# A change to a kernel

A Trainium2 kernel in Tile for eight cores. Each change is traced through the code before it is run; then its result is given, and at the end why.

## The inputs

From the reference program:

~~~python
kernel_name = 'mk_macaron_d1_jaxref_r8_aa2826'
_drawn_inputs = setup_float32
def setup_float32(seed: int=0):
    np.random.seed(seed)
    _w = jnp.asarray
    def _L0_attn_setup():
        import jax, jax.numpy as jnp
        import numpy as np
        from math import sqrt
        ROPE_BASE = 6000.0
        def _rope_tables(seq_len, rope_dim, dtype):
            inv_freq = 1.0 / ROPE_BASE ** (jnp.arange(0, rope_dim, 2, dtype=jnp.float32) / rope_dim)
            t = jnp.arange(seq_len, dtype=jnp.float32)
            freqs = jnp.outer(t, inv_freq)
            emb = jnp.concatenate([freqs, freqs], axis=-1)
            return (jnp.cos(emb).astype(dtype), jnp.sin(emb).astype(dtype))
        def _rotate_half(x):
            x1, x2 = jnp.split(x, 2, axis=-1)
            return jnp.concatenate([-x2, x1], axis=-1)
        key = jax.random.key(0)
        k1, k2, k3 = jax.random.split(key, 3)
        B, S, D = (2, 256, 128)
        H, DK = (16, 64)
        x = jax.random.normal(k1, (B, S, D), dtype=jnp.float32)
        W_qkv = jax.random.normal(k2, (3, H, DK, D), dtype=jnp.float32) * 0.02
        W_o = jax.random.normal(k3, (D, H * DK), dtype=jnp.float32) * 0.02
        return {'x': x, 'W_qkv': W_qkv, 'W_o': W_o}
    _L0_attn_in = _L0_attn_setup()
    def _L0_ffn_setup():
        import jax, jax.numpy as jnp
        import numpy as np
        B, S, D, H, DOUT, E, K = (4, 256, 128, 128, 128, 8, 2)
        key = jax.random.key(0)
        k1, k2, k3, k4 = jax.random.split(key, 4)
        x = jax.random.normal(k1, (B, S, D), dtype=jnp.float32)
        Wr = jax.random.normal(k2, (D, E), dtype=jnp.float32) * 0.02
        Wi = jax.random.normal(k3, (E, D, H), dtype=jnp.float32) * 0.02
        Wo = jax.random.normal(k4, (E, H, DOUT), dtype=jnp.float32) * 0.02
        return {'x': x, 'Wr': Wr, 'Wi': Wi, 'Wo': Wo}
    _L0_ffn_in = _L0_ffn_setup()
    _d = {'L0_attn_x': _L0_attn_in['x'], 'L0_attn_W_qkv': _L0_attn_in['W_qkv'], 'L0_attn_W_o': _L0_attn_in['W_o'], 'L0_ffn_Wr': _L0_ffn_in['Wr'], 'L0_ffn_Wi': _L0_ffn_in['Wi'], 'L0_ffn_Wo': _L0_ffn_in['Wo']}
    _x0 = _d['L0_attn_x']
    _d['L0_attn_x'] = jax.random.normal(jax.random.fold_in(jax.random.key(0), 1), (16, 512, 128), dtype=_x0.dtype)
    del _x0
    return _d
def setup_float32(seed=0):
    import zlib
    import numpy as np
    out = dict(_drawn_inputs(seed))
    spreads = {}
    factors = {'L0_attn_W_qkv': 3.395,
     'L0_attn_W_o': 3.444,
     'L0_ffn_Wr': 5.525,
     'L0_ffn_Wi': 4.832,
     'L0_ffn_Wo': 4.82}
    for name, (base, spread) in spreads.items():
        noise = np.random.default_rng([zlib.crc32(name.encode()), seed]).standard_normal(out[name].shape)
        drawn = base * np.exp(spread * noise) if base else spread * noise
        out[name] = jnp.asarray(drawn.astype(out[name].dtype))
    for name, factor in factors.items():
        out[name] = (out[name] * factor).astype(out[name].dtype)
    return out
def setup_inputs():
    return {k: jnp.asarray(v).astype(jnp.bfloat16) for k, v in setup_float32(0).items()}
~~~

## The kernel

This version passes the check below.

~~~python
import numpy as np
import concourse.bass as bass
import concourse.tile as tile
from concourse import mybir
BF = mybir.dt.bfloat16
F32 = mybir.dt.float32
ACTF = mybir.ActivationFunctionType
ALU = mybir.AluOpType
AX = mybir.AxisListType
S = 512
D = 128
H = 16
DK = 64
E = 8
B = 2
NU = 4
UT = 256
ROPE_BASE = 6000.0
NSTEP = (1, 2, 1, 3)
def input_shard_spec():
    return {"L0_attn_x": (("core_a", "core_b", "hbm"), None, None)}
def _rope_table():
    rope_dim = DK // 2
    inv_freq = 1.0 / ROPE_BASE ** (np.arange(0, rope_dim, 2, dtype=np.float32) / rope_dim)
    t = np.arange(S, dtype=np.float32)
    freqs = np.outer(t, inv_freq).astype(np.float32)
    emb = np.concatenate([freqs, freqs], axis=-1)
    cos, sin = np.cos(emb).T, np.sin(emb).T.copy()
    sin[: rope_dim // 2] *= -1.0
    cos4, sin4 = np.tile(cos, (4, 1)), np.tile(sin, (4, 1))
    tab = np.zeros((128, 2, 2, UT), np.float32)
    for hf in range(2):
        tab[:, hf, 0] = cos4[:, hf * UT : (hf + 1) * UT]
        tab[:, hf, 1] = sin4[:, hf * UT : (hf + 1) * UT]
    return tab.reshape(128, 4 * UT)
class K:
    def __init__(self, tc, ins, outs):
        self.tc, self.nc, self.ins, self.out = tc, tc.nc, ins, outs[0]
    def run(self):
        tc, nc = self.tc, self.nc
        nc.scalar.preload_act_table_set("natural_log_exp_and_others")
        with (
            tc.sbuf_pool(name="per", bufs=1) as per,
            tc.sbuf_pool(name="wk", bufs=2) as wk,
            tc.tile_pool(name="dr", bufs=1, space=bass.MemoryType.DRAM) as dr,
            tc.psum_pool(name="ps", bufs=2) as ps,
        ):
            self.per, self.wk, self.ps, self.dr = per, wk, ps, dr
            every = per.tile([128, NU, 8, 2 * D], BF, name="every")
            self.every = every
            with tc.collective(
                replica_groups=[list(range(8))],
                shared_outs=[every[:]],
                sems=NU,
            ) as cc:
                self.cc = cc
                self.loads()
                self.prologue()
                gens = [self.bg0(), self.bg1(), self.bg2(), self.bg3()]
                for u in range(NU):
                    g = gens[u]
                    for m in range(8):
                        self.Apair(u, m)
                        for _ in range(NSTEP[u]):
                            next(g, None)
                    for _ in g:
                        pass
                self.flushA()
                self.O(3)
                for _ in self.F2(3, fast=True):
                    pass
                self.send(3)
                for u in range(NU):
                    cc.wait_inc(cc.sems[u], 16, acquire=[every[:, u]])
            for u in range(NU):
                b, hf = u // 2, u % 2
                for t in range(2):
                    dst = self.out.rearrange(
                        "(r b) (h t p) d -> b h t p r d", b=B, h=2, t=2
                    )[b, hf, t]
                    eng = nc.sync if t == 0 else nc.scalar
                    eng.dma_start(out=dst, in_=every[:, u, :, t * D : (t + 1) * D])
    def prologue(self):
        ctx = self.ffn_head(F1=0)
        self.weights_ffn()
        self.ffn_router(ctx)
        self.products(ctx, 0, big=True)
        self.products(ctx, 1, big=True)
        self.ffn_sum(ctx, 0, 2)
        self.weights_qk(0)
        self.weights_qk(1)
        self.LT(0)
        self.products(ctx, 2, big=False, act=True)
        self.QK(0, 0, True)
        self.weights_v()
        self.VV(0)
        self.QK(0, 1, True)
        self.relayout(0, 0)
        self.ctx0 = ctx
    def bg0(self):
        self.QK(0, 2, True)
        yield
        self.QK(0, 3, True)
        self.relayout(0, 1)
        yield
        ctx = self.ctx0
        self.products(ctx, 3, big=False)
        self.ffn_sum(ctx, 2, 2)
        yield
        self.LT(1)
        yield
        self.QK(1, 0)
        yield
        self.VV(1)
        yield
        for g in range(1, 4):
            self.QK(1, g)
            if g % 2:
                self.relayout(1, g // 2)
            yield
    def bg1(self):
        ctx = self.ffn_head(F1=1)
        yield
        self.ffn_router(ctx)
        self.bcast_gates(ctx)
        self.weights_o()
        yield
        for t in range(4):
            self.gated(ctx, t)
            yield
            if t % 2:
                self.ffn_sum2(ctx, t - 1, 2)
                yield
        self.LT(2)
        yield
        self.QK(2, 0)
        yield
        self.VV(2)
        yield
        for g in range(1, 4):
            self.QK(2, g)
            if g % 2:
                self.relayout(2, g // 2)
            yield
    def bg2(self):
        self.LT(3)
        yield
        self.QK(3, 0)
        yield
        self.VV(3)
        yield
        for g in range(1, 4):
            self.QK(3, g)
            if g % 2:
                self.relayout(3, g // 2)
            yield
        self.O(0)
        yield
        self.O(1)
        yield
    def bg3(self):
        yield from self.F2(0)
        self.send(0)
        yield from self.F2(1)
        self.send(1)
        self.O(2)
        yield
        yield from self.F2(2)
        self.send(2)
    def w_ps(self, shape, dt=F32, name="w"):
        return self.ps.tile(shape, dt, name=name, tag="w", bufs=2)
    def s_ps(self, shape, dt=F32, name="sb"):
        return self.ps.tile(shape, dt, name=name, tag="s", bufs=2)
    def loads(self):
        nc, per, ins = self.nc, self.per, self.ins
        self.x = per.tile([128, B, 4, D], BF, name="x")
        xin = ins["L0_attn_x"].rearrange("b (t p) d -> p b t d", p=128)
        nc.sync.dma_start(out=self.x[:, 0], in_=xin[:, 0])
        self.wr = per.tile([128, E], BF, name="wr")
        nc.sync.dma_start(out=self.wr[:], in_=ins["L0_ffn_Wr"][:, :])
        self.wi = per.tile([128, E, D], BF, name="wi")
        nc.scalar.dma_start(out=self.wi[:], in_=ins["L0_ffn_Wi"].rearrange("e d h -> d e h"))
        self.wo = per.tile([128, E, D], BF, name="wo")
        nc.scalar.dma_start(out=self.wo[:], in_=ins["L0_ffn_Wo"].rearrange("e h d -> h e d"))
        self.wq_raw = per.tile([128, 24, D], BF, name="wq_raw")
        wq = ins["L0_attn_W_qkv"].rearrange("q (t a) k d -> (a k) (q t) d", a=2)
        for q in range(2):
            nc.sync.dma_start(out=self.wq_raw[:, q * 8 : q * 8 + 8], in_=wq[:, q * 8 : q * 8 + 8])
        tab = nc.inline_tensor(_rope_table(), "rope_c")
        self.tab = per.tile([128, 2, 2, UT], F32, name="tab")
        for hf in range(2):
            nc.sync.dma_start(
                out=self.tab[:, hf].rearrange("p b c -> p (b c)"),
                in_=tab[:, hf * 512 : hf * 512 + 512],
            )
            if hf == 0:
                nc.sync.dma_start(out=self.wq_raw[:, 16:24], in_=wq[:, 16:24])
        nc.sync.dma_start(out=self.x[:, 1], in_=xin[:, 1])
        self.wout_raw = per.tile([128, 8, D], BF, name="wout_raw")
        nc.sync.dma_start(
            out=self.wout_raw[:], in_=ins["L0_attn_W_o"].rearrange("d (c k) -> d c k", c=8)
        )
        self.identf = per.tile([128, 128], F32, name="identf")
        nc.gpsimd.memset(self.identf[:], 1.0)
        nc.gpsimd.affine_select(
            self.identf[:], self.identf[:], [[1, 128]], ALU.is_equal, 0.0, base=0, channel_multiplier=-1
        )
        self.ident = per.tile([128, 128], BF, name="ident")
        nc.vector.tensor_copy(self.ident[:], self.identf[:])
        self.cent = per.tile([128, 128], BF, name="cent")
        nc.vector.tensor_scalar(self.cent[:], self.identf[:], 1.0 / 128.0, None, ALU.subtract)
        self.x1 = [per.tile([128, 2, D], F32, name=f"x1_{u}") for u in range(NU)]
        self.x2 = [per.tile([128, 2, D], F32, name=f"x2_{u}") for u in range(NU)]
        self.eps = per.tile([128, 1], F32, name="eps")
        nc.vector.memset(self.eps[:], 1e-5)
        self.rep = per.tile([128, 4, 8], F32, name="rep")
        nc.gpsimd.memset(self.rep[:], 3.0e38)
        self.rot, self.nop = {}, {}
        self.F = [per.tile([128, 8, 2, UT], BF, name=f"F{u}") for u in range(NU)]
        self.Z = [
            [self.dr.tile([2, 128, 2, 2 * UT], BF, name=f"Z{u}_{k}") for k in range(2)]
            for u in range(NU)
        ]
        self.V = [per.tile([128, 2, H, DK + 1], BF, name=f"V{u}") for u in range(NU)]
        for u in range(NU):
            nc.gpsimd.memset(self.V[u][:, :, :, DK : DK + 1], 1.0)
        self.xT, self.ats, self.res, self.pend = {}, {}, {}, None
    def transpose8(self, src3, name):
        p = self.w_ps([128, 8, 128], BF, name=name)
        for i in range(8):
            self.nc.tensor.transpose(p[:, i], src3[:, i], self.ident[:])
        return p
    def weights_ffn(self):
        nc, per = self.nc, self.per
        p = self.s_ps([128, E, D], name="wiT_p")
        wiT = per.tile([128, E, D], BF, name="wiT")
        for e in range(E):
            nc.tensor.matmul(p[:, e], self.wi[:, e], self.cent[:], start=True, stop=True)
        nc.scalar.copy(wiT[:, 0:4], p[:, 0:4])
        nc.vector.tensor_copy(wiT[:, 4:8], p[:, 4:8])
        self.wall = per.tile([128, E, D], BF, name="wall")
        q = self.s_ps([128, E, D], name="wall_p")
        for e in range(E):
            nc.tensor.matmul(q[:, e], wiT[:, e], self.wo[:, e], start=True, stop=True)
        nc.scalar.copy(self.wall[:, 0:4], q[:, 0:4])
        nc.vector.tensor_copy(self.wall[:, 4:8], q[:, 4:8])
    def weights_router(self):
        nc, per = self.nc, self.per
        p = self.w_ps([128, E], name="wr_p")
        nc.tensor.matmul(p[:], self.cent[:], self.wr[:], start=True, stop=True)
        self.wrf = per.tile([128, E], F32, name="wrf")
        nc.vector.tensor_copy(self.wrf[:], p[:])
        self.wrh = per.tile([128, E], BF, name="wrh")
        nc.vector.tensor_copy(self.wrh[:], self.wrf[:])
        self.wrl = per.tile([128, E], BF, name="wrl")
        nc.vector.tensor_tensor(self.wrl[:], self.wrf[:], self.wrh[:], ALU.subtract)
    def weights_qk(self, q):
        nc, per = self.nc, self.per
        if q == 0:
            self.wN, self.wR, self.wP = [], [], []
        p = self.transpose8(self.wq_raw[:, q * 8 : q * 8 + 8], "wq_p")
        pv = p[:].rearrange("p t (a k) -> p (t a) k", a=2)
        wN = per.tile([128, H, 32], BF, name=f"wN{q}")
        wR = per.tile([128, H, 32], BF, name=f"wR{q}")
        wP = per.tile([128, H, 32], BF, name=f"wP{q}")
        nc.scalar.copy(wR[:], pv[:, :, 0:32])
        nc.scalar.copy(wP[:, :, 0:16], pv[:, :, 16:32])
        nc.scalar.copy(wP[:, :, 16:32], pv[:, :, 0:16])
        nc.scalar.copy(wN[:], pv[:, :, 32:64])
        self.wN.append(wN)
        self.wR.append(wR)
        self.wP.append(wP)
    def weights_v(self):
        p = self.transpose8(self.wq_raw[:, 16:24], "wv_p")
        self.wV = self.per.tile([128, H * DK], BF, name="wV")
        self.nc.scalar.copy(self.wV[:], p[:].rearrange("p t k -> p (t k)"))
    def weights_o(self):
        p = self.transpose8(self.wout_raw, "wout_p")
        self.wOT = self.per.tile([128, 8, D], BF, name="wOT")
        self.nc.scalar.copy(self.wOT[:], p[:])
    def stats(self, xt, nt):
        nc, wk = self.nc, self.wk
        st = wk.tile([128, 4, 6], F32, name="bnst")
        mv = wk.tile([128, 4, 2], F32, name="bnmv")
        rs = wk.tile([128, 4], F32, name="rs", bufs=4)
        for t in range(nt):
            nc.vector.bn_stats(st[:, t], xt[t])
        for t in range(nt):
            nc.vector.bn_aggr(mv[:, t], st[:, t])
        nc.scalar.activation(rs[:, 0:nt], mv[:, 0:nt, 1], ACTF.Ln, bias=self.eps[:])
        nc.scalar.activation(rs[:, 0:nt], rs[:, 0:nt], ACTF.Exp, scale=-0.5)
        return mv, rs
    def ffn_head(self, F1=None, F2=None):
        nc, wk = self.nc, self.wk
        c = {}
        if F1 is not None:
            nt, c["xin"] = 4, self.x[:, F1]
            c["xo"] = [self.x1[2 * F1][:], self.x1[2 * F1 + 1][:]]
            p = self.w_ps([128, nt, D], BF, name="xT_p")
            for t in range(nt):
                nc.tensor.transpose(p[:, t], c["xin"][:, t], self.ident[:])
            xTb = wk.tile([128, 4, D], BF, name="xTb")
            nc.scalar.copy(xTb[:, 0:nt], p[:])
            if F1 == 0:
                self.weights_router()
            lp = self.w_ps([128, nt, E], name="lg_p")
            for t in range(nt):
                nc.tensor.matmul(lp[:, t], xTb[:, t], self.wrh[:], start=True, stop=False)
                nc.tensor.matmul(lp[:, t], xTb[:, t], self.wrl[:], start=False, stop=True)
        else:
            nt, c["xin"] = 2, self.x2[F2][:]
            c["xo"] = [self.res[F2][:]]
            p = self.w_ps([128, nt, D], name="xTf_p")
            for t in range(nt):
                nc.tensor.transpose(p[:, t], c["xin"][:, t], self.identf[:])
            xTb = wk.tile([128, 4, D], BF, name="xTb")
            xTf = wk.tile([128, 2, D], F32, name="xTf")
            nc.scalar.copy(xTf[:], p[:])
            nc.gpsimd.tensor_copy(xTb[:, 0:nt], xTf[:])
            lp = self.w_ps([128, nt, E], name="lg_p")
            for t in range(nt):
                nc.tensor.matmul(lp[:, t], xTf[:, t], self.wrf[:], start=True, stop=True)
        c["mv"], c["rs"] = self.stats([c["xin"][:, t] for t in range(nt)], nt)
        lg = wk.tile([128, nt, E], F32, name=f"lg{nt}")
        nc.vector.tensor_copy(lg[:], lp[:])
        c.update(nt=nt, xTb=xTb, lg=lg, prods={})
        return c
    def ffn_router(self, c):
        nc, wk = self.nc, self.wk
        nt, lg, rs = c["nt"], c["lg"], c["rs"]
        mx = wk.tile([128, nt, 8], F32, name=f"mx{nt}")
        for t in range(nt):
            nc.vector.max(mx[:, t], lg[:, t])
        ex = wk.tile([128, nt, E], F32, name=f"ex{nt}")
        nc.vector.tensor_tensor(
            ex[:], lg[:], mx[:, :, 0:1].to_broadcast([128, nt, E]), ALU.subtract
        )
        nc.vector.tensor_tensor(
            ex[:], ex[:], rs[:, 0:nt].unsqueeze(2).to_broadcast([128, nt, E]), ALU.mult
        )
        nc.scalar.activation(ex[:], ex[:], ACTF.Exp)
        nc.vector.tensor_copy(self.rep[:, 0:nt, 0:2], mx[:, :, 0:2])
        lr = wk.tile([128, nt, E], F32, name=f"lr{nt}")
        for t in range(nt):
            nc.vector.match_replace(lr[:, t], self.rep[:, t], lg[:, t], -3.0e38)
        g = wk.tile([128, nt, E], F32, name=f"g{nt}")
        nc.vector.tensor_tensor(g[:], lg[:], lr[:], ALU.not_equal)
        nc.vector.tensor_tensor(g[:], g[:], ex[:], ALU.mult)
        sm = wk.tile([128, nt], F32, name=f"sm{nt}")
        nc.vector.reduce_sum(sm[:], ex[:], axis=AX.X)
        nc.vector.reciprocal(sm[:], sm[:])
        nc.vector.scalar_tensor_tensor(sm[:], sm[:], 0.5, rs[:, 0:nt], ALU.mult, ALU.mult)
        nc.vector.tensor_tensor(
            g[:], g[:], sm[:].unsqueeze(2).to_broadcast([128, nt, E]), ALU.mult
        )
        c["g"] = g
    def products(self, c, t, big, act=False):
        nc, wk = self.nc, self.wk
        g, xTb = c["g"], c["xTb"]
        nq = 1 if big else 2
        ne = E // nq
        outp = []
        for q in range(nq):
            y = self.s_ps([128, E, D], name="yb_p") if big else self.w_ps([128, 4, D], name="y_p")
            for z in range(ne // 4):
                e0 = q * 4 + z * 4
                nc.tensor.matmul(
                    y[:, z * 4 : z * 4 + 4].rearrange("p e d -> p (e d)"),
                    xTb[:, t],
                    self.wall[:, e0 : e0 + 4].rearrange("p e d -> p (e d)"),
                    start=True,
                    stop=True,
                )
            pr = wk.tile([128, ne, D], BF, name="yprod%d" % nq, bufs=4)
            if act:
                for e in range(ne):
                    nc.scalar.activation(
                        pr[:, e], y[:, e], ACTF.Copy, scale=g[:, t, q * ne + e : q * ne + e + 1]
                    )
            else:
                nc.vector.tensor_tensor(
                    pr[:],
                    y[:],
                    g[:, t, q * ne : q * ne + ne].unsqueeze(2).to_broadcast([128, ne, D]),
                    ALU.mult,
                )
            outp += [pr[:, e] for e in range(ne)]
        c["prods"][t] = outp
    def ffn_out(self, c, t0, n, o):
        xo = c["xo"][t0 // 2]
        self.nc.vector.tensor_tensor(xo[:, 0:n], c["xin"][:, t0 : t0 + n], o[:], ALU.add)
    def ffn_sum(self, c, t0, n):
        nc = self.nc
        o = self.w_ps([128, n, D], name="ffo_p")
        for t in range(n):
            for e in range(E):
                nc.tensor.matmul(
                    o[:, t], self.ident[:], c["prods"][t0 + t][e], start=e == 0, stop=e == E - 1
                )
        self.ffn_out(c, t0, n, o)
    def bcast_gates(self, c):
        nc, wk = self.nc, self.wk
        nt = c["nt"]
        p = self.w_ps([nt * E, 128], name="gT_p")
        nc.tensor.transpose(p[:], c["g"][:].rearrange("p t e -> p (t e)"), self.identf[:])
        gT = wk.tile([nt * E, 128], BF, name=f"gT{nt}")
        nc.scalar.copy(gT[:], p[:])
        gd = self.dr.tile([nt * E, 128], BF, name="gd%d" % self.nc.next_id())
        nc.sync.dma_start(out=gd[:], in_=gT[:])
        gb = wk.tile([128, nt * E, 128], BF, name=f"gb{nt}", bufs=1)
        nc.sync.dma_start(
            out=gb[:].rearrange("p a b -> p (a b)"),
            in_=gd[:].rearrange("a b -> (a b)").unsqueeze(0).to_broadcast([128, nt * E * 128]),
        )
        c["gb"] = gb
    def gated(self, c, t):
        nc, wk = self.nc, self.wk
        xg = wk.tile([128, E, 128], BF, name="xg", bufs=4)
        nc.vector.tensor_tensor(
            xg[:],
            c["xTb"][:, t].unsqueeze(1).to_broadcast([128, E, 128]),
            c["gb"][:, t * E : t * E + E],
            ALU.mult,
        )
        c["prods"][t] = xg
    def ffn_sum2(self, c, t0, n):
        nc = self.nc
        o = self.w_ps([128, n, D], name="ffo_p")
        for t in range(n):
            for e in range(E):
                nc.tensor.matmul(
                    o[:, t], c["prods"][t0 + t][:, e], self.wall[:, e], start=e == 0, stop=e == E - 1
                )
        self.ffn_out(c, t0, n, o)
    def F2(self, u, fast=False):
        self.res[u] = self.wk.tile([128, 2, D], BF, name="res")
        c = self.ffn_head(F2=u)
        yield
        self.ffn_router(c)
        if fast:
            self.products(c, 0, big=True)
            self.products(c, 1, big=True)
            self.ffn_sum(c, 0, 2)
            return
        self.bcast_gates(c)
        yield
        for t in range(2):
            self.gated(c, t)
            yield
        self.ffn_sum2(c, 0, 2)
        yield
    def LT(self, u):
        nc, wk = self.nc, self.wk
        xt = [self.x1[u][:, t] for t in range(2)]
        mv, rs = self.stats(xt, 2)
        xh = wk.tile([128, 2, D], BF, name="xhb")
        eng = nc.vector
        for t in range(2):
            eng.tensor_scalar(
                xh[:, t], xt[t], mv[:, t, 0:1], rs[:, t : t + 1], ALU.subtract, ALU.mult
            )
        p = self.w_ps([128, UT], BF, name="xbT_p")
        for t in range(2):
            nc.tensor.transpose(p[:, t * 128 : t * 128 + 128], xh[:, t], self.ident[:])
        self.xT[u] = wk.tile([128, UT], BF, name="xbT")
        nc.scalar.copy(self.xT[u][:], p[:])
    def QK(self, u, i, big=False):
        nc, wk = self.nc, self.wk
        xT = self.xT[u]
        if i == 0:
            pool, sfx = (self.per, "0") if u == 0 else (wk, "")
            self.rot[u] = pool.tile([128, 4, 2, UT], BF, name="rot" + sfx, bufs=1)
            self.nop[u] = pool.tile([128, 4, 2, UT], BF, name="nop" + sfx, bufs=1)
        c = slice(i * 4, i * 4 + 4)
        flat = lambda w: w[:, c].rearrange("p a b -> p (a b)")
        pr = wk.tile([128, 2, 2, UT], BF, name="qkprod", bufs=4)
        if big:
            rb = self.s_ps([128, 2, 2, UT], name="qrb_p")
        for q in range(2):
            r = rb[:, q] if big else self.w_ps([128, 2, UT], name="qr_p")
            nc.tensor.matmul(r[:, 0], flat(self.wR[q]), xT[:], start=True, stop=True)
            nc.tensor.matmul(r[:, 1], flat(self.wP[q]), xT[:], start=True, stop=True)
            if not big:
                nc.vector.tensor_tensor(pr[:, q], r[:], self.tab[:, u % 2], ALU.mult)
        if big:
            nc.vector.tensor_tensor(
                pr[:], rb[:], self.tab[:, u % 2].unsqueeze(1).to_broadcast([128, 2, 2, UT]), ALU.mult
            )
        nc.gpsimd.tensor_tensor(self.rot[u][:, i], pr[:, :, 0], pr[:, :, 1], ALU.add)
        n = self.w_ps([128, 2, UT], name="qn_p")
        for q in range(2):
            nc.tensor.matmul(n[:, q], flat(self.wN[q]), xT[:], start=True, stop=True)
        nc.scalar.copy(self.nop[u][:, i], n[:])
    def relayout(self, u, k):
        nc = self.nc
        z = self.Z[u][k]
        for rn, src in enumerate((self.rot[u], self.nop[u])):
            nc.sync.dma_start(
                out=z[:, :, rn].rearrange("g w c -> w g c"),
                in_=src[:, 2 * k : 2 * k + 2].rearrange("w g q c -> w g (q c)"),
            )
        nc.sync.dma_start(
            out=self.F[u][:, 4 * k : 4 * k + 4].rearrange("w m q c -> w m (q c)"),
            in_=z[:].rearrange("g (j w) r c -> (w r) (g j) c", j=2),
        )
    def VV(self, u):
        nc = self.nc
        for t in range(2):
            for q in range(2):
                v = self.w_ps([128, 8, DK], name="v_p")
                nc.tensor.matmul(
                    v[:].rearrange("p a b -> p (a b)"),
                    self.xT[u][:, t * 128 : t * 128 + 128],
                    self.wV[:, q * 512 : q * 512 + 512],
                    start=True,
                    stop=True,
                )
                nc.scalar.copy(self.V[u][:, t, q * 8 : q * 8 + 8, 0:DK], v[:])
    def Apair(self, u, m):
        nc, wk, ps = self.nc, self.wk, self.ps
        b, hf = u // 2, u % 2
        if m == 0:
            self.ats[u] = wk.tile([128, 2, H, DK], BF, name="at", bufs=3)
        blocks = []
        if hf == 1:
            blocks.append([(2 * b, 0, 0, 256, 0), (2 * b, 1, 0, 256, 256)])
        blocks.append([(u, 0, 0, 256, 0), (u, 1, 128, 128, 256)])
        pts = []
        i = m // 2
        for blk in blocks:
            w = blk[-1][3] + blk[-1][4]
            s = ps.tile([128, 2, 512], F32, name="s_p", tag="s", bufs=2)
            for ku, kt, q0, n, off in blk:
                if u > 0:
                    for a in range(2):
                        nc.tensor.matmul(
                            s[:, a, off : off + n],
                            self.F[ku][a * 64 : a * 64 + 64, m, 1, kt * 128 : kt * 128 + 128],
                            self.F[u][a * 64 : a * 64 + 64, m, 0, q0 : q0 + n],
                            start=True,
                            stop=True,
                        )
                    continue
                for src, st, sp in (("rot", True, False), ("nop", False, True)):
                    for a in range(2):
                        j = ((m % 2) * 2 + a) * 32
                        kk = getattr(self, src)[ku]
                        qq = getattr(self, src)[u]
                        nc.tensor.matmul(
                            s[:, a, off : off + n],
                            kk[j : j + 32, i, 1, kt * 128 : kt * 128 + 128],
                            qq[j : j + 32, i, 0, q0 : q0 + n],
                            start=st,
                            stop=sp,
                            tile_position=(j, 0),
                        )
            pt = wk.tile([128, 2, 512], BF, name="pt", bufs=6)
            nc.scalar.activation(pt[:, :, 0:w], s[:, :, 0:w], ACTF.Exp, scale=0.125)
            pts.append(pt)
        dg = pts[-1][:].rearrange("p a (c k) -> p a c k", c=2)[:, :, :, 0:128]
        nc.gpsimd.affine_select(
            dg, dg, [[0, 2], [0, 2], [1, 128]], ALU.is_ge, 0.0, base=0, channel_multiplier=-1
        )
        self.flushA()
        self.pend = (u, m, pts)
    def flushA(self):
        if self.pend is None:
            return
        nc, wk, ps = self.nc, self.wk, self.ps
        u, m, pts = self.pend
        self.pend = None
        b, hf = u // 2, u % 2
        o = ps.tile([128, 2, 2, DK + 1], F32, name="o_p", tag="o", bufs=2)
        for qt in range(2):
            for a in range(2):
                mm = []
                if hf == 1:
                    mm += [(2 * b, 0, pts[0][:, a, qt * 128 : qt * 128 + 128])]
                    mm += [(2 * b, 1, pts[0][:, a, 256 + qt * 128 : 256 + qt * 128 + 128])]
                mm += [(u, 0, pts[-1][:, a, qt * 128 : qt * 128 + 128])]
                if qt == 1:
                    mm += [(u, 1, pts[-1][:, a, 256:384])]
                for k, (ku, kt, l) in enumerate(mm):
                    nc.tensor.matmul(
                        o[:, qt, a], l, self.V[ku][:, kt, 2 * m + a], start=k == 0, stop=k == len(mm) - 1
                    )
        rc = wk.tile([128, 2, 2], F32, name="rc")
        nc.vector.reciprocal(rc[:], o[:, :, :, DK])
        nc.vector.tensor_tensor(
            self.ats[u][:, :, 2 * m : 2 * m + 2, :],
            o[:, :, :, 0:DK],
            rc[:].unsqueeze(3).to_broadcast([128, 2, 2, DK]),
            ALU.mult,
        )
    def O(self, u):
        nc, wk = self.nc, self.wk
        at = self.ats[u]
        aT = wk.tile([128, 8, UT], BF, name="aT")
        for g in range(2):
            p = self.w_ps([128, 4, UT], BF, name="aT_p")
            for c in range(4):
                for t in range(2):
                    m = g * 4 + c
                    nc.tensor.transpose(
                        p[:, c, t * 128 : t * 128 + 128],
                        at[:, t, 2 * m : 2 * m + 2].rearrange("p a k -> p (a k)"),
                        self.ident[:],
                    )
            if u == 3:
                nc.vector.tensor_copy(aT[:, g * 4 : g * 4 + 4], p[:])
            else:
                nc.scalar.copy(aT[:, g * 4 : g * 4 + 4], p[:])
        o = self.w_ps([128, 2, D], name="wo_p")
        for t in range(2):
            for c in range(8):
                nc.tensor.matmul(
                    o[:, t], aT[:, c, t * 128 : t * 128 + 128], self.wOT[:, c], start=c == 0, stop=c == 7
                )
        nc.vector.tensor_tensor(self.x2[u][:], self.x1[u][:], o[:], ALU.add)
    def send(self, u):
        self.cc.remote_dma_broadcast_einops(
            self.every[:, u],
            self.res[u][:].rearrange("p t d -> p (t d)"),
            remote_sem=self.cc.sems[u],
            repeat="R p f -> S p R f",
        )
def kernel(tc: tile.TileContext, ins: dict, outs: list) -> None:
    K(tc, ins, outs).run()
~~~

## The check

Each version is built for the chip and then run in the instruction-level simulator with its race detector on. The run must end, and the outputs must be finite and agree with the reference within bounds. A version can fail by a data race, a semaphore race, a deadlock, NaN or inf, wrong values, a read of memory that it has not written, or a refusal by the build. The simulator fills memory that was never written with NaN and refuses most reads of bytes that still belong to an earlier tile. Tile gives a tile its slot at its first write; tiles of one tag take their slots in the order in which the code first writes them, while other ready work may be reordered; a deadlock over slots is found when the kernel is built.

## Change 1, to the kernel above

~~~diff
--- before.py
+++ after.py
@@ -1,3 +1,4 @@
+import ml_dtypes
 import numpy as np
 import concourse.bass as bass
 import concourse.tile as tile
@@ -16,7 +17,6 @@
 NU = 4
 UT = 256
 ROPE_BASE = 6000.0
-NSTEP = (1, 2, 1, 3)
 def input_shard_spec():
     return {"L0_attn_x": (("core_a", "core_b", "hbm"), None, None)}
 def _rope_table():
@@ -28,7 +28,7 @@
     cos, sin = np.cos(emb).T, np.sin(emb).T.copy()
     sin[: rope_dim // 2] *= -1.0
     cos4, sin4 = np.tile(cos, (4, 1)), np.tile(sin, (4, 1))
-    tab = np.zeros((128, 2, 2, UT), np.float32)
+    tab = np.zeros((128, 2, 2, UT), ml_dtypes.bfloat16)
     for hf in range(2):
         tab[:, hf, 0] = cos4[:, hf * UT : (hf + 1) * UT]
         tab[:, hf, 1] = sin4[:, hf * UT : (hf + 1) * UT]
@@ -56,19 +56,20 @@
                 self.cc = cc
                 self.loads()
                 self.prologue()
-                gens = [self.bg0(), self.bg1(), self.bg2(), self.bg3()]
-                for u in range(NU):
-                    g = gens[u]
-                    for m in range(8):
-                        self.Apair(u, m)
-                        for _ in range(NSTEP[u]):
-                            next(g, None)
-                    for _ in g:
-                        pass
+                sched = self.schedule()
+                for n in range(32):
+                    self.Apair(n // 8, n % 8)
+                    for f, *a in sched.get(n, []):
+                        f(*a)
                 self.flushA()
-                self.O(3)
-                for _ in self.F2(3, fast=True):
-                    pass
+                self.OT(3, 3)
+                self.OM(3)
+                self.F2h(3)
+                self.router(("F2", 3))
+                c = self.ctx["F2", 3]
+                self.products(c, 0, big=True)
+                self.products(c, 1, big=True)
+                self.ffn_sum(c, 0, 2)
                 self.send(3)
                 for u in range(NU):
                     cc.wait_inc(cc.sems[u], 16, acquire=[every[:, u]])
@@ -81,92 +82,99 @@
                     eng = nc.sync if t == 0 else nc.scalar
                     eng.dma_start(out=dst, in_=every[:, u, :, t * D : (t + 1) * D])
     def prologue(self):
-        ctx = self.ffn_head(F1=0)
+        self.ctx = {}
+        self.F1h(0)
         self.weights_ffn()
-        self.ffn_router(ctx)
-        self.products(ctx, 0, big=True)
-        self.products(ctx, 1, big=True)
-        self.ffn_sum(ctx, 0, 2)
+        c = self.ctx["F1", 0]
+        self.ffn_router(c)
         self.weights_qk(0)
         self.weights_qk(1)
-        self.LT(0)
-        self.products(ctx, 2, big=False, act=True)
-        self.QK(0, 0, True)
+        self.products(c, 0, big=True)
+        self.products(c, 1, big=True, act=4)
+        self.ffn_sum(c, 0, 2)
+        self.LTs(0)
+        self.LTx(0)
+        self.QKa(0, 0, big=True)
+        self.QKn(0, 0)
+        self.products(c, 2, big=False, act=4)
         self.weights_v()
-        self.VV(0)
-        self.QK(0, 1, True)
-        self.relayout(0, 0)
-        self.ctx0 = ctx
-    def bg0(self):
-        self.QK(0, 2, True)
-        yield
-        self.QK(0, 3, True)
-        self.relayout(0, 1)
-        yield
-        ctx = self.ctx0
-        self.products(ctx, 3, big=False)
-        self.ffn_sum(ctx, 2, 2)
-        yield
-        self.LT(1)
-        yield
-        self.QK(1, 0)
-        yield
-        self.VV(1)
-        yield
-        for g in range(1, 4):
-            self.QK(1, g)
-            if g % 2:
-                self.relayout(1, g // 2)
-            yield
-    def bg1(self):
-        ctx = self.ffn_head(F1=1)
-        yield
-        self.ffn_router(ctx)
-        self.bcast_gates(ctx)
-        self.weights_o()
-        yield
-        for t in range(4):
-            self.gated(ctx, t)
-            yield
-            if t % 2:
-                self.ffn_sum2(ctx, t - 1, 2)
-                yield
-        self.LT(2)
-        yield
-        self.QK(2, 0)
-        yield
-        self.VV(2)
-        yield
-        for g in range(1, 4):
-            self.QK(2, g)
-            if g % 2:
-                self.relayout(2, g // 2)
-            yield
-    def bg2(self):
-        self.LT(3)
-        yield
-        self.QK(3, 0)
-        yield
-        self.VV(3)
-        yield
-        for g in range(1, 4):
-            self.QK(3, g)
-            if g % 2:
-                self.relayout(3, g // 2)
-            yield
-        self.O(0)
-        yield
-        self.O(1)
-        yield
-    def bg3(self):
-        yield from self.F2(0)
-        self.send(0)
-        yield from self.F2(1)
-        self.send(1)
-        self.O(2)
-        yield
-        yield from self.F2(2)
-        self.send(2)
+    def schedule(self):
+        QKa, QKn, V, relay = self.QKa, self.QKn, self.VV, self.relayout
+        c0 = self.ctx["F1", 0]
+        d = {}
+        def at(n, *steps):
+            d.setdefault(n, []).extend(steps)
+        def qk(n, u, g):
+            at(n, (QKa, u, g), (QKn, u, g))
+        def f1g(t):
+            self.gated(self.ctx["F1", 1], t)
+        def f1s(t):
+            self.ffn_sum2(self.ctx["F1", 1], t, 2)
+        def f2g(u):
+            for t in range(2):
+                self.gated(self.ctx["F2", u], t)
+        def f2s(u):
+            self.ffn_sum2(self.ctx["F2", u], 0, 2)
+            self.send(u)
+        at(0, (V, 0, 0), (V, 0, 1))
+        qk(0, 0, 1)
+        at(0, (relay, 0, 0))
+        qk(1, 0, 2)
+        at(1, (self.products, c0, 3, False))
+        at(2, (self.ffn_sum, c0, 2, 2), (self.LTs, 1))
+        qk(3, 0, 3)
+        at(3, (relay, 0, 1), (self.LTx, 1))
+        qk(4, 1, 0)
+        at(4, (V, 1, 0), (self.F1h, 1))
+        qk(5, 1, 1)
+        at(5, (relay, 1, 0), (V, 1, 1))
+        qk(6, 1, 2)
+        at(6, (self.router, ("F1", 1)))
+        qk(7, 1, 3)
+        at(7, (relay, 1, 1), (self.bcast, ("F1", 1)))
+        at(8, (self.weights_o,), (self.OT, 0, 0), (self.OT, 0, 1))
+        at(9, (self.OT, 0, 2), (self.OT, 0, 3))
+        at(10, (self.OM, 0), (f1g, 0), (f1g, 1))
+        at(11, (f1s, 0), (self.LTs, 2), (f1g, 2))
+        at(12, (self.LTx, 2), (f1g, 3), (f1s, 2))
+        qk(12, 2, 0)
+        at(13, (V, 2, 0), (self.LTs, 3))
+        qk(13, 2, 1)
+        at(13, (relay, 2, 0), (V, 2, 1))
+        qk(14, 2, 2)
+        at(14, (self.LTx, 3))
+        qk(15, 2, 3)
+        at(15, (relay, 2, 1))
+        at(16, (self.F2h, 0))
+        qk(16, 3, 0)
+        at(17, (self.router, ("F2", 0)), (self.bcast, ("F2", 0)), (V, 3, 0))
+        qk(18, 3, 1)
+        at(18, (relay, 3, 0), (V, 3, 1))
+        qk(19, 3, 2)
+        at(19, (self.OT, 1, 0), (self.OT, 1, 1))
+        qk(20, 3, 3)
+        at(20, (relay, 3, 1), (self.OT, 1, 2), (self.OT, 1, 3))
+        at(21, (self.OM, 1))
+        at(22, (f2g, 0))
+        at(23, (f2s, 0), (self.F2h, 1))
+        at(24, (self.router, ("F2", 1)), (self.bcast, ("F2", 1)), (self.OT, 2, 0))
+        at(25, (self.OT, 2, 1), (self.OT, 2, 2), (self.OT, 2, 3))
+        at(26, (self.OM, 2))
+        at(27, (f2g, 1), (self.F2h, 2))
+        at(28, (f2s, 1), (self.router, ("F2", 2)), (self.bcast, ("F2", 2)), (self.OT, 3, 0))
+        at(29, (self.OT, 3, 1))
+        at(30, (f2g, 2))
+        at(31, (f2s, 2), (self.OT, 3, 2))
+        return d
+    def F1h(self, b):
+        self.ctx["F1", b] = self.ffn_head(F1=b)
+    def F2h(self, u):
+        self.res[u] = self.wk.tile([128, 2, D], BF, name="res")
+        self.ctx["F2", u] = self.ffn_head(F2=u)
+    def router(self, key):
+        self.ffn_router(self.ctx[key])
+    def bcast(self, key):
+        self.bcast_gates(self.ctx[key])
     def w_ps(self, shape, dt=F32, name="w"):
         return self.ps.tile(shape, dt, name=name, tag="w", bufs=2)
     def s_ps(self, shape, dt=F32, name="sb"):
@@ -183,18 +191,13 @@
         self.wo = per.tile([128, E, D], BF, name="wo")
         nc.scalar.dma_start(out=self.wo[:], in_=ins["L0_ffn_Wo"].rearrange("e h d -> h e d"))
         self.wq_raw = per.tile([128, 24, D], BF, name="wq_raw")
-        wq = ins["L0_attn_W_qkv"].rearrange("q (t a) k d -> (a k) (q t) d", a=2)
+        wq = ins["L0_attn_W_qkv"].rearrange("q h (pl j) d -> (h pl) q j d", j=8)
         for q in range(2):
-            nc.sync.dma_start(out=self.wq_raw[:, q * 8 : q * 8 + 8], in_=wq[:, q * 8 : q * 8 + 8])
+            nc.sync.dma_start(out=self.wq_raw[:, q * 8 : q * 8 + 8], in_=wq[:, q])
         tab = nc.inline_tensor(_rope_table(), "rope_c")
-        self.tab = per.tile([128, 2, 2, UT], F32, name="tab")
-        for hf in range(2):
-            nc.sync.dma_start(
-                out=self.tab[:, hf].rearrange("p b c -> p (b c)"),
-                in_=tab[:, hf * 512 : hf * 512 + 512],
-            )
-            if hf == 0:
-                nc.sync.dma_start(out=self.wq_raw[:, 16:24], in_=wq[:, 16:24])
+        self.tab = per.tile([128, 2, 2, UT], BF, name="tab")
+        nc.sync.dma_start(out=self.tab[:].rearrange("p a b c -> p (a b c)"), in_=tab[:, :])
+        nc.sync.dma_start(out=self.wq_raw[:, 16:24], in_=wq[:, 2])
         nc.sync.dma_start(out=self.x[:, 1], in_=xin[:, 1])
         self.wout_raw = per.tile([128, 8, D], BF, name="wout_raw")
         nc.sync.dma_start(
@@ -211,6 +214,7 @@
         nc.vector.tensor_scalar(self.cent[:], self.identf[:], 1.0 / 128.0, None, ALU.subtract)
         self.x1 = [per.tile([128, 2, D], F32, name=f"x1_{u}") for u in range(NU)]
         self.x2 = [per.tile([128, 2, D], F32, name=f"x2_{u}") for u in range(NU)]
+        self.rcs = per.tile([128, NU, 8, 2, 2], F32, name="rcs")
         self.eps = per.tile([128, 1], F32, name="eps")
         nc.vector.memset(self.eps[:], 1e-5)
         self.rep = per.tile([128, 4, 8], F32, name="rep")
@@ -224,7 +228,7 @@
         self.V = [per.tile([128, 2, H, DK + 1], BF, name=f"V{u}") for u in range(NU)]
         for u in range(NU):
             nc.gpsimd.memset(self.V[u][:, :, :, DK : DK + 1], 1.0)
-        self.xT, self.ats, self.res, self.pend = {}, {}, {}, None
+        self.xT, self.xh, self.ats, self.aT, self.res, self.pend = {}, {}, {}, {}, {}, None
     def transpose8(self, src3, name):
         p = self.w_ps([128, 8, 128], BF, name=name)
         for i in range(8):
@@ -257,23 +261,20 @@
     def weights_qk(self, q):
         nc, per = self.nc, self.per
         if q == 0:
-            self.wN, self.wR, self.wP = [], [], []
+            self.wQ, self.wP = [], []
         p = self.transpose8(self.wq_raw[:, q * 8 : q * 8 + 8], "wq_p")
-        pv = p[:].rearrange("p t (a k) -> p (t a) k", a=2)
-        wN = per.tile([128, H, 32], BF, name=f"wN{q}")
-        wR = per.tile([128, H, 32], BF, name=f"wR{q}")
-        wP = per.tile([128, H, 32], BF, name=f"wP{q}")
-        nc.scalar.copy(wR[:], pv[:, :, 0:32])
-        nc.scalar.copy(wP[:, :, 0:16], pv[:, :, 16:32])
-        nc.scalar.copy(wP[:, :, 16:32], pv[:, :, 0:16])
-        nc.scalar.copy(wN[:], pv[:, :, 32:64])
-        self.wN.append(wN)
-        self.wR.append(wR)
+        w = per.tile([128, H, DK], BF, name=f"wQ{q}")
+        nc.scalar.copy(w[:].rearrange("d h (pl j) -> d j (h pl)", j=8), p[:])
+        wP = per.tile([128, H, 2, 16], BF, name=f"wP{q}")
+        wv = w[:].rearrange("d h (z k) -> d h z k", z=4)
+        for z in range(2):
+            nc.gpsimd.tensor_copy(wP[:, :, z], wv[:, :, 1 - z])
+        self.wQ.append(w)
         self.wP.append(wP)
     def weights_v(self):
         p = self.transpose8(self.wq_raw[:, 16:24], "wv_p")
         self.wV = self.per.tile([128, H * DK], BF, name="wV")
-        self.nc.scalar.copy(self.wV[:], p[:].rearrange("p t k -> p (t k)"))
+        self.nc.scalar.copy(self.wV[:].rearrange("d (p j) -> d j p", j=8), p[:])
     def weights_o(self):
         p = self.transpose8(self.wout_raw, "wout_p")
         self.wOT = self.per.tile([128, 8, D], BF, name="wOT")
@@ -354,7 +355,7 @@
             g[:], g[:], sm[:].unsqueeze(2).to_broadcast([128, nt, E]), ALU.mult
         )
         c["g"] = g
-    def products(self, c, t, big, act=False):
+    def products(self, c, t, big, act=0):
         nc, wk = self.nc, self.wk
         g, xTb = c["g"], c["xTb"]
         nq = 1 if big else 2
@@ -372,18 +373,17 @@
                     stop=True,
                 )
             pr = wk.tile([128, ne, D], BF, name="yprod%d" % nq, bufs=4)
-            if act:
-                for e in range(ne):
-                    nc.scalar.activation(
-                        pr[:, e], y[:, e], ACTF.Copy, scale=g[:, t, q * ne + e : q * ne + e + 1]
-                    )
-            else:
-                nc.vector.tensor_tensor(
-                    pr[:],
-                    y[:],
-                    g[:, t, q * ne : q * ne + ne].unsqueeze(2).to_broadcast([128, ne, D]),
-                    ALU.mult,
+            na = act // nq
+            for e in range(ne - na, ne):
+                nc.scalar.activation(
+                    pr[:, e], y[:, e], ACTF.Copy, scale=g[:, t, q * ne + e : q * ne + e + 1]
                 )
+            nc.vector.tensor_tensor(
+                pr[:, 0 : ne - na],
+                y[:, 0 : ne - na],
+                g[:, t, q * ne : q * ne + ne - na].unsqueeze(2).to_broadcast([128, ne - na, D]),
+                ALU.mult,
+            )
             outp += [pr[:, e] for e in range(ne)]
         c["prods"][t] = outp
     def ffn_out(self, c, t0, n, o):
@@ -432,65 +432,59 @@
                     o[:, t], c["prods"][t0 + t][:, e], self.wall[:, e], start=e == 0, stop=e == E - 1
                 )
         self.ffn_out(c, t0, n, o)
-    def F2(self, u, fast=False):
-        self.res[u] = self.wk.tile([128, 2, D], BF, name="res")
-        c = self.ffn_head(F2=u)
-        yield
-        self.ffn_router(c)
-        if fast:
-            self.products(c, 0, big=True)
-            self.products(c, 1, big=True)
-            self.ffn_sum(c, 0, 2)
-            return
-        self.bcast_gates(c)
-        yield
-        for t in range(2):
-            self.gated(c, t)
-            yield
-        self.ffn_sum2(c, 0, 2)
-        yield
-    def LT(self, u):
+    def LTs(self, u):
         nc, wk = self.nc, self.wk
         xt = [self.x1[u][:, t] for t in range(2)]
         mv, rs = self.stats(xt, 2)
         xh = wk.tile([128, 2, D], BF, name="xhb")
-        eng = nc.vector
         for t in range(2):
+            eng = nc.vector if u == 0 else nc.gpsimd
             eng.tensor_scalar(
                 xh[:, t], xt[t], mv[:, t, 0:1], rs[:, t : t + 1], ALU.subtract, ALU.mult
             )
+        self.xh[u] = xh
+    def LTx(self, u):
+        nc, wk = self.nc, self.wk
+        xh = self.xh[u]
         p = self.w_ps([128, UT], BF, name="xbT_p")
         for t in range(2):
             nc.tensor.transpose(p[:, t * 128 : t * 128 + 128], xh[:, t], self.ident[:])
         self.xT[u] = wk.tile([128, UT], BF, name="xbT")
         nc.scalar.copy(self.xT[u][:], p[:])
-    def QK(self, u, i, big=False):
+    def QKa(self, u, i, big=False):
         nc, wk = self.nc, self.wk
         xT = self.xT[u]
         if i == 0:
-            pool, sfx = (self.per, "0") if u == 0 else (wk, "")
-            self.rot[u] = pool.tile([128, 4, 2, UT], BF, name="rot" + sfx, bufs=1)
-            self.nop[u] = pool.tile([128, 4, 2, UT], BF, name="nop" + sfx, bufs=1)
-        c = slice(i * 4, i * 4 + 4)
-        flat = lambda w: w[:, c].rearrange("p a b -> p (a b)")
+            self.rot[u] = wk.tile([128, 4, 2, UT], BF, name="rot")
+            self.nop[u] = wk.tile([128, 4, 2, UT], BF, name="nop")
         pr = wk.tile([128, 2, 2, UT], BF, name="qkprod", bufs=4)
         if big:
             rb = self.s_ps([128, 2, 2, UT], name="qrb_p")
         for q in range(2):
             r = rb[:, q] if big else self.w_ps([128, 2, UT], name="qr_p")
-            nc.tensor.matmul(r[:, 0], flat(self.wR[q]), xT[:], start=True, stop=True)
-            nc.tensor.matmul(r[:, 1], flat(self.wP[q]), xT[:], start=True, stop=True)
+            nc.tensor.matmul(r[:, 0], self.wQ[q][:, i * 4 : i * 4 + 4, 0:32], xT[:], start=True, stop=True)
+            nc.tensor.matmul(
+                r[:, 1],
+                self.wP[q][:, i * 4 : i * 4 + 4].rearrange("p a z b -> p (a z b)"),
+                xT[:],
+                start=True,
+                stop=True,
+            )
             if not big:
                 nc.vector.tensor_tensor(pr[:, q], r[:], self.tab[:, u % 2], ALU.mult)
         if big:
             nc.vector.tensor_tensor(
                 pr[:], rb[:], self.tab[:, u % 2].unsqueeze(1).to_broadcast([128, 2, 2, UT]), ALU.mult
             )
-        nc.gpsimd.tensor_tensor(self.rot[u][:, i], pr[:, :, 0], pr[:, :, 1], ALU.add)
+        eng = nc.vector if big else nc.gpsimd
+        eng.tensor_tensor(self.rot[u][:, i], pr[:, :, 0], pr[:, :, 1], ALU.add)
+    def QKn(self, u, i):
         n = self.w_ps([128, 2, UT], name="qn_p")
         for q in range(2):
-            nc.tensor.matmul(n[:, q], flat(self.wN[q]), xT[:], start=True, stop=True)
-        nc.scalar.copy(self.nop[u][:, i], n[:])
+            self.nc.tensor.matmul(
+                n[:, q], self.wQ[q][:, i * 4 : i * 4 + 4, 32:64], self.xT[u][:], start=True, stop=True
+            )
+        self.nc.scalar.copy(self.nop[u][:, i], n[:])
     def relayout(self, u, k):
         nc = self.nc
         z = self.Z[u][k]
@@ -503,19 +497,18 @@
             out=self.F[u][:, 4 * k : 4 * k + 4].rearrange("w m q c -> w m (q c)"),
             in_=z[:].rearrange("g (j w) r c -> (w r) (g j) c", j=2),
         )
-    def VV(self, u):
+    def VV(self, u, t):
         nc = self.nc
-        for t in range(2):
-            for q in range(2):
-                v = self.w_ps([128, 8, DK], name="v_p")
-                nc.tensor.matmul(
-                    v[:].rearrange("p a b -> p (a b)"),
-                    self.xT[u][:, t * 128 : t * 128 + 128],
-                    self.wV[:, q * 512 : q * 512 + 512],
-                    start=True,
-                    stop=True,
-                )
-                nc.scalar.copy(self.V[u][:, t, q * 8 : q * 8 + 8, 0:DK], v[:])
+        for q in range(2):
+            v = self.w_ps([128, 8, DK], name="v_p")
+            nc.tensor.matmul(
+                v[:].rearrange("p a b -> p (a b)"),
+                self.xT[u][:, t * 128 : t * 128 + 128],
+                self.wV[:, q * 512 : q * 512 + 512],
+                start=True,
+                stop=True,
+            )
+            nc.scalar.copy(self.V[u][:, t, q * 8 : q * 8 + 8, 0:DK], v[:])
     def Apair(self, u, m):
         nc, wk, ps = self.nc, self.wk, self.ps
         b, hf = u // 2, u % 2
@@ -584,32 +577,31 @@
                     nc.tensor.matmul(
                         o[:, qt, a], l, self.V[ku][:, kt, 2 * m + a], start=k == 0, stop=k == len(mm) - 1
                     )
-        rc = wk.tile([128, 2, 2], F32, name="rc")
-        nc.vector.reciprocal(rc[:], o[:, :, :, DK])
+        rc = self.rcs[:, u, m]
+        nc.vector.reciprocal(rc, o[:, :, :, DK])
         nc.vector.tensor_tensor(
             self.ats[u][:, :, 2 * m : 2 * m + 2, :],
             o[:, :, :, 0:DK],
-            rc[:].unsqueeze(3).to_broadcast([128, 2, 2, DK]),
+            rc.unsqueeze(3).to_broadcast([128, 2, 2, DK]),
             ALU.mult,
         )
-    def O(self, u):
-        nc, wk = self.nc, self.wk
+    def OT(self, u, g):
+        nc = self.nc
         at = self.ats[u]
-        aT = wk.tile([128, 8, UT], BF, name="aT")
-        for g in range(2):
-            p = self.w_ps([128, 4, UT], BF, name="aT_p")
-            for c in range(4):
-                for t in range(2):
-                    m = g * 4 + c
-                    nc.tensor.transpose(
-                        p[:, c, t * 128 : t * 128 + 128],
-                        at[:, t, 2 * m : 2 * m + 2].rearrange("p a k -> p (a k)"),
-                        self.ident[:],
-                    )
-            if u == 3:
-                nc.vector.tensor_copy(aT[:, g * 4 : g * 4 + 4], p[:])
-            else:
-                nc.scalar.copy(aT[:, g * 4 : g * 4 + 4], p[:])
+        if g == 0:
+            self.aT[u] = self.wk.tile([128, 8, UT], BF, name="aT")
+        p = self.w_ps([128, 2, UT], BF, name="aT_p")
+        for c in range(2):
+            m = g * 2 + c
+            for t in range(2):
+                nc.tensor.transpose(
+                    p[:, c, t * 128 : t * 128 + 128],
+                    at[:, t, 2 * m : 2 * m + 2].rearrange("p a k -> p (a k)"),
+                    self.ident[:],
+                )
+        nc.vector.tensor_copy(self.aT[u][:, g * 2 : g * 2 + 2], p[:])
+    def OM(self, u):
+        nc, aT = self.nc, self.aT[u]
         o = self.w_ps([128, 2, D], name="wo_p")
         for t in range(2):
             for c in range(8):
~~~

### Trace

1. Hunks in diff order.
 - Rope table: now bfloat16, and loaded by one DMA into a BF `tab`.
 - `run`, `prologue`, `schedule`: a table of steps replaces the generators.
 - `loads`: `wq` is split as `(h pl) q j d`; `rcs` is a new `per` tile of 512 B.
 - `weights_qk` and `weights_v`: `wQ` replaces `wN` and `wR`, and GpSimd fills `wP`.
 - `products`: `act` becomes a count of blocks for ScalarE.
 - `LT` splits into `LTs`/`LTx`, `QK` into `QKa`/`QKn`, `O` into `OT`/`OM`. `VV` takes `t`.
 - `rot` and `nop` both move to `wk` with two slots.

2. Weight layout. W_qkv is (3,16,64,128). With j=8, pl runs over 8, so `(h pl)` has 128 values with stride 1024, one mergeable partition step. `wq_raw[:, q*8+j]` holds rows hp for residue j. After `transpose8`, p[d, j, h*8+pl] is the weight for k = pl*8+j. The copy goes to `w[:].rearrange("d h (pl j) -> d j (h pl)", j=8)`. There h steps 64 and pl steps 8 over 8 values, so they merge, and the element lands at w[d,h,pl*8+j]. `wV` with `"d (p j) -> d j p"` gives column hp*8+j = h*64+k. Both match the earlier column order.

3. `wP`: with z=4, `wv[:, :, 1]` is k 16..31 and `wv[:, :, 0]` is k 0..15. z=0 takes the first and z=1 the second, which is the old swap. Source and destination are SBUF, so GpSimd meets no PSUM operand. `w` is written by the ScalarE copy just before, a dependency Tile sees.

4. Is `self.wQ[q][:, i*4:i*4+4, 0:32]` a legal stationary operand? It is [128, 4, 32] with steps 64 and 1: dim 0 carries the partitions and the two later dims give 128 columns. The order is (head, k), as the flat `wR` had. The ISA operand has several step/count pairs, so the shape is encodable. Whether the builder insists on a flat 2-D weight cannot be seen. The output `r[:, 0]` is 256 fp32, and the pair of 256s fills one 2 KiB bank.

5. Table: float32 cos and sin are assigned into a bfloat16 array, then loaded into a BF tile, so the DMA makes no cast. `r[:]` is fp32 PSUM times BF SBUF into BF `pr`, with only one PSUM input on VectorE. `ffn_out` mixes the same dtypes for the batch inputs. The added error is a bf16 rounding of cos and sin, the size of the rounding of `pr` itself.

6. `products` counts. act=4, big: nq=1, na=4, so ScalarE does e 4..7 and VectorE 0..3; y is two banks and the split falls on the bank boundary. act=4, small: na=2, ScalarE e 2,3 and VectorE 0,1, both in one bank; Tile serializes a same-bank pair within a tensor. act=0: an empty loop and the full width. Every element of `pr` is written once.

7. Attention u=0. `Apair(0, m)` reads rot and nop at i=m//2. i=0 comes from the prologue; i=1 at n=0, needed at n=2; i=2 at n=1, needed at n=4; i=3 at n=3, needed at n=6. V[0] is written at n=0, and the first flush is inside `Apair(0,1)`. No read precedes its write.

8. Attention u=1..3. relay(0,0) follows `qk(0,0,1)`, and relay(0,1) follows `qk(3,0,3)`. relay(1,*) run at 5 and 7, before n=8. relay(2,*) run at 13 and 15, before n=16. relay(3,*) run at 18 and 20, before n=24. V[1] is done at 4 and 5, V[2] at 13, V[3] at 17 and 18.

9. Can `rot` be overwritten while `Apair(0,*)` still reads it? rot[2] is first written at n=12 into rot[0]'s slot, and the last read is `Apair(0,7)` at n=7. rot[3] at n=16 takes rot[1], last read by the relay at n=7. `nop` has the same trips. Space: 4 KiB × 2 × 2 = 16 KiB against the earlier 8 + 8 KiB. `wQ`+`wP` is 6 KiB as before, and `tab` shrinks by 2 KiB, which covers `rcs`.

10. Other slots. `xbT` (2): xT[2] at n=12 takes xT[0], last read at n=3; xT[3] at n=14 takes xT[1], last read at n=7. `xTb` (2): the F2 0 head at 16 takes F1 0 (last read n=1), F2 1 at 23 takes F1 1 (n=12), F2 2 at 27 takes F2 0 (n=22), F2 3 takes F2 1 (n=27, `f2g` before). `aT` (2): aT[2] at 24 follows OM(0) at 10; aT[3] at 28 follows OM(1) at 21. `gb2` (1): written 17, 24, 28 and read 22, 27, 30, alternating. `yprod2` (4): tokens 2 and 3 fill four, freed by `ffn_sum` at n=2. No first write waits on a reader placed later in the code.

11. `res` (2): `F2h(2)` calls tile() at 27 before `f2s(1)` writes res[1] at 28. The slot is taken at first write, and those run 0, 1, 2, 3. res[2] at n=31 needs send(0), issued at 23.

12. F1 batch 1: head at 4, router 6, bcast 7. `gated` 0 and 1 run at 10, `f1s(0)` at 11 writes x1[2], then `LTs(2)`. `gated` 2 at 11 and 3 at 12, `f1s(2)` at 12 writes x1[3], then `LTs(3)` at 13. `xg` has four slots. `ffn_sum(c0,2,2)` at n=2 writes x1[1] ahead of `LTs(1)` in the same list.

13. Does `OT` read `ats` before it is written? OT(0,*) at 8 and 9 comes after `Apair(1,0)` flushed (0,7). OT(2,0) at 24 follows the flush of (2,7). OT(3,0) at 28 needs m 0,1, flushed at 25 and 26. OT(3,1) at 29 needs 2,3, flushed at 27 and 28. OT(3,2) at 31 needs 4,5, flushed at 29 and 30. OT(3,3) follows `flushA`. `wOT` exists from n=8, before OM(0) at 10, and x2[u] from OM at 10, 21, 26 precedes the heads at 16, 23, 27.

14. PSUM: `w` tiles stay at most 2 KiB, two banks; `s` is two slots of two banks; `o` (1040 B) takes two. That makes eight. `LTs`/`LTx` and `OT`/`OM` hold no `w` tile across steps.

15. `rc` is `rcs[:, u, m]`, [128,2,2], unsqueezed to [128,2,2,64], and each (u, m) has its own bytes. GpSimd `tensor_scalar` in `LTs` reads SBUF x1, `mv` and `rs` only. Sends stay four, one per semaphore, against `wait_inc(cc.sems[u], 16, ...)`.

16. Weighing. No ordering, slot, space or layout fault appears. The riskiest new access is the strided three-dim weight read in `QKa`/`QKn`; the region `0:32` of four heads gives exactly 128 columns in the old order. The GpSimd `tensor_scalar` is next, all in SBUF. The forecast is a pass, with a small remainder for a builder refusal.

Verdict before the run: it passes the check (chance of passing: 84 in 100).

### Result

The version was refused by the build.

~~~text
AssertionError: matmul: the stationary operand (lhsT) lowers to [[1024, 128], [64, 4], [1, 32]], which must be a [K, M] pattern with exactly one free dimension (got 3 dims including the partition dim); slice or rearrange lhsT so its free dims merge (the compiler back end: "RHS AP can only have one free dimension")
~~~

## Trying a fix

The message refuses a stationary operand [[1024, 128], [64, 4], [1, 32]]: row step 1024 over 128 partitions, then four heads 64 apart, 32 elements each. That is `self.wQ[q][:, i * 4 : i * 4 + 4, 0:32]` in `QKa`, from a tile [128, H, DK]. Step 64 is not 32, so the two free dims cannot merge into the one that matmul demands. The slice `32:64` in `QKn` has the same pattern. Change 1 brought this in by replacing the separate `wR` and `wN` with `wQ`. A repair can keep each half of four heads contiguous. Laying the tile out as [128, 2, H, 32] does so at the same size; a rearrange at the matmul alone could not. The evacuation and the source of `wP` must follow that layout.

~~~diff
--- before.py
+++ after.py
@@ -264,8 +264,10 @@
             self.wQ, self.wP = [], []
         p = self.transpose8(self.wq_raw[:, q * 8 : q * 8 + 8], "wq_p")
-        w = per.tile([128, H, DK], BF, name=f"wQ{q}")
-        nc.scalar.copy(w[:].rearrange("d h (pl j) -> d j (h pl)", j=8), p[:])
+        w = per.tile([128, 2, H, 32], BF, name=f"wQ{q}")
+        pv = p[:].rearrange("d j (h z pl) -> d z j h pl", z=2, pl=4)
+        for z in range(2):
+            nc.scalar.copy(w[:, z].rearrange("d h (pl j) -> d j h pl", j=8), pv[:, z])
         wP = per.tile([128, H, 2, 16], BF, name=f"wP{q}")
-        wv = w[:].rearrange("d h (z k) -> d h z k", z=4)
+        wv = w[:, 0].rearrange("d h (z k) -> d h z k", z=2)
         for z in range(2):
             nc.gpsimd.tensor_copy(wP[:, :, z], wv[:, :, 1 - z])
@@ -463,5 +465,11 @@
         for q in range(2):
             r = rb[:, q] if big else self.w_ps([128, 2, UT], name="qr_p")
-            nc.tensor.matmul(r[:, 0], self.wQ[q][:, i * 4 : i * 4 + 4, 0:32], xT[:], start=True, stop=True)
+            nc.tensor.matmul(
+                r[:, 0],
+                self.wQ[q][:, 0, i * 4 : i * 4 + 4].rearrange("p a k -> p (a k)"),
+                xT[:],
+                start=True,
+                stop=True,
+            )
             nc.tensor.matmul(
                 r[:, 1],
@@ -483,5 +491,9 @@
         for q in range(2):
             self.nc.tensor.matmul(
-                n[:, q], self.wQ[q][:, i * 4 : i * 4 + 4, 32:64], self.xT[u][:], start=True, stop=True
+                n[:, q],
+                self.wQ[q][:, 1, i * 4 : i * 4 + 4].rearrange("p a k -> p (a k)"),
+                self.xT[u][:],
+                start=True,
+                stop=True,
             )
         self.nc.scalar.copy(self.nop[u][:, i], n[:])
~~~

Each weight slice now has 4 × 32 = 128 contiguous elements and flattens to one free dim. The tile stays at 1024 elements per partition. The two copies have shape [128, 8, 16, 4] on both sides and map k = z*32 + pl*8 + j as before. The new risk is a refusal of that three-free-dim copy, which other instructions here already match in rank. A later fault hidden by the refusal is the larger remainder. Chance of passing: 83 in 100.

The patched version passed the check.

The run confirms that the build accepts the flattened weight slices and that the outputs of the patched version, which was not run on a chip, agree with the reference. It does not test each hunk alone. The patch cures the fault for the check, with no order added and the change kept. It gives up the single ScalarE copy per weight group, now two. The code shows no other place to mend. Contiguous halves are one way to meet the rule, not the only one: one uniform step over the 128 elements would merge too.

## Why change 1 failed

The deciding rule is the builder's, and the message states it: a matmul's stationary operand has one free dim beside the partition dim. Two free dims of more than one element merge only where the outer step equals the inner step times the inner count. Before the change, `wR` and `wN` were separate `[128, H, 32]` tiles, and `flat` turned any four heads into one run of 128. The pattern carries no offset, so which of the two slices was met first is not said; likely it is the prologue's `self.QKa(0, 0, big=True)`.

On a chip. The build refuses this version, so no program exists and nothing reaches a chip.

The trace in hindsight. Step 4 is where the trace went astray. It computed the right steps, 64 and 1, then argued that the "ISA operand has several step/count pairs, so the shape is encodable", and left open whether a flat weight is required. That the general operand form holds several pairs does not show that the stationary operand of a matmul may use them.

The printed code gave a warning. Before the change every weight slice of `QK` went through `flat`. The changed code still flattens `wP` with `"p a z b -> p (a z b)"` but drops the flattening for `wQ`, where it is impossible. Step 16 named this read as the riskiest and still left only a small remainder for a refusal. Step 2 checked the contents of the new layout, which were right, but not the operand made from it.

To carry over. When a change gives a matmul a new stationary operand, write out its step/count pairs and check that the free dims of more than one element merge into one: each outer step must equal the inner step times the inner count.
